# Rework of PSUM bank use and engine split: unit transposes over all eight banks, accumulator evacuation moved to ScalarE, aggregation starting on the score banks

A Trainium2 kernel in raw Bass, reviewed for correctness before it was run.

## The reference

~~~python
import numpy as np
import jax
import jax.numpy as jnp
def _softmax(x, axis=-1):
    return jax.nn.softmax(x, axis=axis)
def _gelu(x):
    return jax.nn.gelu(x, approximate=True)
def _silu(x):
    return jax.nn.silu(x)
def _sigmoid(x):
    return jax.nn.sigmoid(x)
def _layernorm(x, axis=-1, eps=1e-05):
    m = jnp.mean(x, axis=axis, keepdims=True)
    v = jnp.var(x, axis=axis, keepdims=True)
    return (x - m) / jnp.sqrt(v + eps)
def _scatter_add(tgt, idx, src, axis=0):
    return tgt.at[idx].add(src)
def _segment_sum(src, seg, n):
    return jax.ops.segment_sum(src, seg, n)
kernel_name = 'mk_adj_preln_d2_adj_r2_103d2d'
def setup_inputs(seed: int=0):
    np.random.seed(seed)
    _w = jnp.asarray
    def _rec_inputs():
        import jax
        import jax.numpy as jnp
        _gk = jax.random.key(seed)
        x = -0.000929 + 1 * jax.random.normal(jax.random.fold_in(_gk, 1), (4096, 128), jnp.float32)
        _w = (1.0 + jnp.arange(4096, dtype=jnp.float32)) ** (-0.5)
        _w = _w / _w.mean()
        _pij = jnp.clip(0.000976562 * _w[:, None] * _w[None, :], 0.0, 1.0)
        _a = jax.random.uniform(jax.random.fold_in(_gk, 2), (4096, 4096)) < _pij
        _a = jnp.logical_or(_a, jnp.eye(4096, dtype=bool))
        _af = _a.astype(jnp.float32)
        adj = _af
        return (x, adj)
    x, adj = _rec_inputs()
    def _L0_gnn_setup():
        import jax, jax.numpy as jnp
        import numpy as np
        N = 4096
        D = 128
        EDGE_P = 0.005
        key = jax.random.key(seed)
        kx, ka, kb = jax.random.split(key, 3)
        x = jax.random.normal(kx, (N, D), dtype=jnp.float32)
        adj = (jax.random.uniform(ka, (N, N)) < EDGE_P).astype(jnp.float32)
        adj = jnp.maximum(adj, jnp.eye(N, dtype=jnp.float32))
        beta = jax.random.uniform(kb, (1,), dtype=jnp.float32)
        return {'x': x, 'adj': adj, 'beta': beta}
    _L0_gnn_all = _L0_gnn_setup()
    _L0_gnn_in = {k: v for k, v in _L0_gnn_all.items() if k in ('beta',)}
    del _L0_gnn_all
    def _L1_gnn_setup():
        import jax, jax.numpy as jnp
        import numpy as np
        key = jax.random.key(seed)
        k1, k2, k3, k4 = jax.random.split(key, 4)
        n, in_dim, out_dim = (8192, 128, 128)
        h = jax.random.normal(k1, (n, in_dim), dtype=jnp.float32)
        adj = jax.random.uniform(k2, (n, n), dtype=jnp.float32)
        W_self = jax.random.normal(k3, (in_dim, out_dim), dtype=jnp.float32) * (1.0 / np.sqrt(in_dim))
        W_neigh = jax.random.normal(k4, (in_dim, out_dim), dtype=jnp.float32) * (1.0 / np.sqrt(in_dim))
        return {'h': h, 'adj': adj, 'W_self': W_self, 'W_neigh': W_neigh}
    _L1_gnn_all = _L1_gnn_setup()
    _L1_gnn_in = {k: v for k, v in _L1_gnn_all.items() if k in ('W_self', 'W_neigh')}
    del _L1_gnn_all
    return {'x': x, 'adj': adj, 'L0_gnn_beta': _L0_gnn_in['beta'], 'L1_gnn_W_self': _L1_gnn_in['W_self'], 'L1_gnn_W_neigh': _L1_gnn_in['W_neigh']}
def reference(x, adj, L0_gnn_beta, L1_gnn_W_self, L1_gnn_W_neigh):
    import jax
    import jax.numpy as jnp
    def _L0_gnn_ref(x, adj, beta):
        import jax, jax.numpy as jnp
        import numpy as np
        N = 4096
        D = 128
        EDGE_P = 0.005
        norm2 = jnp.linalg.norm(x, axis=1, keepdims=True)
        cos = beta[0] * (x @ x.T) / (norm2 @ norm2.T + 1e-07)
        masked = cos + (1.0 - adj) * -1000000000.0
        P = jax.nn.softmax(masked, axis=1)
        return P @ x
    def _L1_gnn_ref(h, adj, W_self, W_neigh):
        import jax, jax.numpy as jnp
        import numpy as np
        deg = jnp.clip(jnp.sum(adj, axis=1, keepdims=True), 1.0)
        h_neigh = adj @ h / deg
        return h @ W_self + h_neigh @ W_neigh
    h = jnp.maximum(_layernorm(x, axis=-1), 0.0)
    x = x + _L0_gnn_ref(h, adj, L0_gnn_beta)
    h = jnp.maximum(_layernorm(x, axis=-1), 0.0)
    x = x + _L1_gnn_ref(h, adj, L1_gnn_W_self, L1_gnn_W_neigh)
    return x
_drawn_inputs = setup_inputs
def setup_inputs(seed=0):
    import zlib
    import numpy as np
    out = dict(_drawn_inputs(seed))
    spreads = {}
    factors = {}
    for name, (base, spread) in spreads.items():
        noise = np.random.default_rng([zlib.crc32(name.encode()), seed]).standard_normal(out[name].shape)
        drawn = base * np.exp(spread * noise) if base else spread * noise
        out[name] = jnp.asarray(drawn.astype(out[name].dtype))
    for name, factor in factors.items():
        out[name] = (out[name] * factor).astype(out[name].dtype)
    return out
~~~

## The kernel before

This version passed the check below.

~~~python
import concourse.bass as bass
from concourse import mybir
from contextlib import ExitStack
def gnn_program(nc, x_in, adj_in, beta_in, w_self_in, w_neigh_in, out):
    fp32, fp16, bf16, fp8 = mybir.dt.float32, mybir.dt.float16, mybir.dt.bfloat16, mybir.dt.float8e4
    u8 = mybir.dt.uint8
    ALU, ACT = mybir.AluOpType, mybir.ActivationFunctionType
    N, D = x_in.shape
    P = 128
    T = N // P
    ROWS = 512
    TPS = ROWS // P
    NS = N // ROWS
    PAIRS = T // 2
    PIECES = PAIRS // 2
    PW = 4 * P
    UNROLL = 4
    WS = 1024.0
    HS = 256.0
    CREDIT_ADJ = 3
    E_BITS = 14
    LN2 = 0.6931471805599453
    MASK = 2.0 ** 30
    EPS = 1e-5
    FP8_ONE, FP8_MINUS_ONE = 0x38, 0xB8
    TW = 2 * D + 1
    x_v = x_in.rearrange("(t p) d -> p t d", p=P)
    out_v = out.rearrange("(t p) d -> p t d", p=P)
    adj_v = adj_in.rearrange("(t p) j -> p t j", p=P)
    ctx = ExitStack()
    with ctx:
        def sb(name, shape, dt):
            return ctx.enter_context(nc.sbuf_tensor(name, shape, dt))
        def sem(name):
            return ctx.enter_context(nc.semaphore(name))
        adj_tb = sb("adj_t", [P, NS * T * ROWS], u8)
        x_sb = sb("x_sb", [P, T * D], fp32)
        table = sb("table", [P, T * TW], fp16)
        unit_t = sb("unit_t", [P, 2 * N], fp16)
        stage = sb("stage", [P, 2 * TPS * PW], fp32)
        adjm1b = sb("adjm1", [P, 2 * TPS * 2 * P], u8)
        e_hi = sb("e_hi", [P, 2 * 2 * ROWS], fp16)
        e_lo = sb("e_lo", [P, 2 * 2 * ROWS], fp16)
        acc_sb = sb("acc_sb", [P, TPS * TW], fp32)
        small = sb("small", [P, 48], fp32)
        scales2 = sb("scales2", [P, 2 * T], fp32)
        mask_id = sb("mask_id", [P, P], bf16)
        mean_h = sb("mean_h", [P, D], fp32)
        zeros_w = sb("zeros_w", [P, P], fp16)
        ps = ctx.enter_context(nc.psum_tensor("ps", [P, 8, 512], fp32))
        adj_t = adj_tb[:, :].bitcast(fp8)
        adjm1 = adjm1b[:, :].bitcast(fp8)
        room = [0]
        def early(count, dt):
            size = count * (2 if dt == fp16 else 4)
            ap = adj_t[:, room[0]:room[0] + size].bitcast(dt)
            room[0] += size
            return ap
        u_f = early(T * D, fp32)
        h_f = early(T * D, fp32)
        stats = early(T * 6, fp32)
        mv = early(T * 2, fp32)
        ident = early(P, fp32)
        ones_w = early(P, fp16)
        var_e, rstd, scale_h, bias_h, norm2, norm2_g, rnorm = [early(T, fp32) for _ in range(7)]
        neg_half = small[:, 32:40]
        c_scale = small[:, 40:44]
        c_minus = small[:, 44:48]
        h2_f = unit_t[:, :].bitcast(fp32)
        room2 = [0]
        def late(count, dt):
            size = count * (2 if dt == fp16 else 4) // 4
            ap = stage[:, room2[0]:room2[0] + size]
            room2[0] += size
            return ap if dt == fp32 else ap.bitcast(dt)
        w_in = late(2 * D, fp32)
        w_hi, w_lo = late(2 * D, fp16), late(2 * D, fp16)
        ident2 = late(P, fp16)
        neigh = late(ROWS, fp32)
        neigh_p = late(2 * ROWS, fp16)
        parts_t = late(4 * ROWS, fp16)
        beta = small[:, 0:1]
        beta_s = small[:, 1:2]
        exp_scale = small[:, 2:3]
        exp_bias = small[:, 3:4]
        b_sq = small[:, 4:5]
        b_zero = small[:, 5:6]
        b_inv = small[:, 6:7]
        b_keep = small[:, 7:8]
        b_pos = small[:, 8:9]
        no_edge = small[:, 12:16]
        den_s = small[:, 16:20]
        rden = small[:, 20:24]
        stats2 = small[:, 24:30]
        mv2 = small[:, 30:32]
        mean2 = scales2[:, 0:T]
        var2 = scales2[:, T:2 * T]
        def post_bank(g):
            return 4 * (g % 2) if g < NS - 1 else 4 * ((g + 1) % 2)
        def tab(t, lo=0, hi=TW):
            return table[:, t * TW + lo:t * TW + hi]
        tab_v = table[:, :].rearrange("p (t w) -> p t w", w=TW)
        acc_v = acc_sb[:, :].rearrange("p (t w) -> p t w", w=TW)
        XP = 4
        TX = T // XP
        s_x = [sem(f"x_loaded{i}") for i in range(XP)]
        s_beta = sem("beta_loaded")
        s_w = sem("weights_loaded")
        s_stage = [sem(f"stage_loaded{i}") for i in range(2)]
        s_out = sem("out_stored")
        s_ident = sem("ident_ready")
        s_first = sem("constants_ready")
        s_maskid = sem("mask_identity_ready")
        s_step = sem("dve_step")
        s_var = sem("variance_ready")
        s_rstd = sem("rstd_ready")
        s_scales = sem("scales_ready")
        s_h = sem("h_ready")
        s_norm2 = sem("norm2_ready")
        s_rnorm = sem("rnorm_ready")
        s_unit = sem("unit_ready")
        s_tp = sem("transposed")
        s_uhi = sem("unit_hi_ready")
        s_ulo = sem("unit_lo_ready")
        s_hh = sem("table_high_by_gpsimd")
        s_hh_act = sem("table_high_by_scalar")
        s_tab = sem("table_ready")
        s_cs = sem("colsum_ready")
        s_adjm1 = sem("adjm1_ready")
        s_scores = sem("scores_ready")
        s_ehi = sem("exp_hi_ready")
        s_exp = sem("exp_ready")
        s_elo = sem("exp_lo_ready")
        s_adjt = sem("adj_t_ready")
        s_pvhi = sem("pv_high_done")
        s_pvlo = sem("pv_low_done")
        s_evac = sem("acc_evacuated")
        s_den = sem("denominator_step")
        s_rows = sem("rows_step")
        s_pool_waited = sem("pool_waited")
        s_dve_waited = sem("dve_waited")
        s_var2 = sem("variance2_ready")
        s_pool2 = sem("pool_step2")
        s_rs2 = sem("scales2_ready")
        s_h2 = sem("h2_ready")
        s_hh2 = sem("table2_high_ready")
        s_tab2 = sem("table2_ready")
        s_ident2 = sem("ident2_ready")
        s_agg = sem("agg_ready")
        s_aggden = sem("agg_step")
        s_neigh = sem("neigh_ready")
        s_wsplit = sem("weights_split")
        s_post_t = sem("post_transposed")
        s_post_c = sem("post_copied")
        s_post_m = sem("post_multiplied")
        s_res = sem("result_ready")
        RS = 8
        CREDIT = 2
        ONE = 1
        block = ctx.enter_context(nc.Block())
        @block.sync
        def _(sp):
            sp.dma_start(beta, beta_in.partition_broadcast(P)).then_inc(s_beta, 16)
            for i in range(XP):
                sp.dma_start(x_sb[:, i * TX * D:(i + 1) * TX * D].rearrange("p (t d) -> p t d", d=D),
                             x_v[:, TX * i:TX * (i + 1), :]).then_inc(s_x[i], 16)
            with sp.Fori(0, NS) as s:
                with sp.Fori(0, PIECES // 2) as q:
                    for i in range(2):
                        sp.wait_ge(s_adjm1, s * PAIRS + q * 4 + (2 * i - 4 + 2 + CREDIT_ADJ))
                        sp.dma_start(stage[:, i * TPS * PW:(i + 1) * TPS * PW].rearrange("p (t c) -> p t c", c=PW),
                                     adj_v[:, bass.ds(s * TPS, TPS), bass.ds(q * 2 * PW + i * PW, PW)]
                                     ).then_inc(s_stage[i], 16)
            sp.wait_ge(s_adjm1, NS * PAIRS + CREDIT_ADJ)
            sp.dma_start(w_in[:, 0:D], w_neigh_in).then_inc(s_w, 16)
            sp.dma_start(w_in[:, D:2 * D], w_self_in).then_inc(s_w, 16)
            for g in range(NS):
                sp.wait_ge(s_res, g + 1)
                sp.dma_start(out_v[:, g * TPS:(g + 1) * TPS, :],
                             x_sb[:, g * ROWS:(g + 1) * ROWS].rearrange("p (t d) -> p t d", d=D)).then_inc(s_out, 16)
            sp.wait_ge(s_out, 16 * NS)
        @block.gpsimd
        def _(pool):
            pool.memset(c_scale, HS).then_inc(s_first, 1)
            pool.memset(c_minus, -1.0).then_inc(s_first, 1)
            pool.memset(neg_half, -0.5).then_inc(s_first, 1)
            pool.memset(ident, 0.0).then_inc(s_ident, 1)
            pool.memset(ones_w, 1.0).then_inc(s_first, 1)
            pool.memset(zeros_w[:, :], 0.0).then_inc(s_first, 1)
            pool.memset(tab_v[:, :, 2 * D:TW], 1.0).then_inc(s_first, 1)
            pool.wait_ge(s_ident, 1)
            pool.affine_select(out=ident, in_=ident, compare_op=ALU.not_equal, fill=1.0, base=0,
                               pattern=[[-1, P]], channel_multiplier=1).then_inc(s_ident, 1)
            pool.wait_ge(s_first, 3)
            hv = h_f.rearrange("p (t d) -> p t d", d=D)
            def high_parts(g):
                pool.wait_ge(s_h, (g + 1) * TPS)
                pool.tensor_copy(tab_v[:, g * TPS:(g + 1) * TPS, D:2 * D], hv[:, g * TPS:(g + 1) * TPS, :]).then_inc(s_hh, 1)
            def low_parts(g):
                a, b = g * TPS, (g + 1) * TPS
                if g < 2:
                    pool.wait_ge(s_hh, g + 1)
                else:
                    pool.wait_ge(s_hh_act, g - 1)
                pool.tensor_tensor(tab_v[:, a:b, 0:D], hv[:, a:b, :], tab_v[:, a:b, D:2 * D], ALU.subtract
                                   ).then_inc(s_tab, 1)
            def inverse_std(i):
                part = slice(i * TX, (i + 1) * TX)
                pool.wait_ge(s_var, i + 1)
                pool.tensor_tensor(rstd[:, part], var_e[:, part], neg_half, ALU.pow).then_inc(s_rstd, 1)
            def inverse_norm(i):
                part = slice(i * TX, (i + 1) * TX)
                pool.wait_ge(s_norm2, i + 1)
                pool.tensor_tensor(rnorm[:, part], norm2_g[:, part], neg_half, ALU.pow).then_inc(s_rnorm, 1)
            inverse_std(0)
            inverse_std(1)
            inverse_std(2)
            inverse_norm(0)
            inverse_std(3)
            for i in range(1, XP):
                inverse_norm(i)
            def convert(u):
                slot, half = u // 2, u % 2
                src = stage[:, slot * TPS * PW:(slot + 1) * TPS * PW].rearrange("p (t c) -> p t c", c=PW)
                dst = adjm1b[:, half * TPS * 2 * P:(half + 1) * TPS * 2 * P].rearrange("p (t c) -> p t c", c=2 * P)
                pool.tensor_scalar(dst, src[:, :, half * 2 * P:(half + 1) * 2 * P], -FP8_MINUS_ONE, FP8_MINUS_ONE,
                                   ALU.mult, ALU.add).then_inc(s_adjm1, 1)
            def scales_of_x2(s):
                var, mean = var2[:, s * TPS:(s + 1) * TPS], mean2[:, s * TPS:(s + 1) * TPS]
                at = s * 3
                pool.wait_ge(s_var2, (s + 1) * TPS)
                pool.tensor_tensor(var, var, neg_half[:, 0:TPS], ALU.pow).then_inc(s_pool2, 1)
                pool.wait_ge(s_pool2, at + 1)
                pool.tensor_tensor(var, var, c_scale, ALU.mult).then_inc(s_pool2, 1)
                pool.wait_ge(s_pool2, at + 2)
                pool.tensor_tensor(mean, mean, var, ALU.mult).then_inc(s_pool2, 1)
                pool.wait_ge(s_pool2, at + 3)
                pool.tensor_tensor(mean, mean, c_minus, ALU.mult).then_inc(s_rs2, 1)
            for n in range(PAIRS):
                if n % 2 == 0:
                    pool.wait_ge(s_stage[n // 2 % 2], (n // UNROLL + 1) * 16)
                if n >= 2:
                    pool.wait_ge(s_scores, n - 1 + CREDIT)
                convert(n % UNROLL)
                if n == 1:
                    high_parts(0)
                    low_parts(0)
                    high_parts(1)
                    low_parts(1)
                elif n % 2 == 0 and 4 <= n + 2 < PAIRS:
                    low_parts(n // 2 + 1)
            for s in range(1, NS):
                with pool.Fori(0, PAIRS // UNROLL) as k:
                    for u in range(UNROLL):
                        if u % 2 == 0:
                            pool.wait_ge(s_stage[u // 2], (k + (s * (PIECES // 2) + 1)) * 16)
                        pool.wait_ge(s_scores, k * UNROLL + (s * PAIRS + u - 1 + CREDIT))
                        pool.sem_inc(s_pool_waited, 1)
                        convert(u)
                if s >= 2:
                    scales_of_x2(s - 2)
            scales_of_x2(NS - 2)
            pool.wait_ge(s_adjm1, NS * PAIRS + CREDIT_ADJ)
            pool.memset(ident2, 0.0).then_inc(s_ident2, 1)
            pool.wait_ge(s_ident2, 1)
            pool.affine_select(out=ident2, in_=ident2, compare_op=ALU.not_equal, fill=1.0, base=0,
                               pattern=[[-1, P]], channel_multiplier=1).then_inc(s_ident2, 1)
            scales_of_x2(NS - 1)
        @block.scalar
        def _(act):
            act.preload_act_table(ACT.Exp)
            def unit_high(g):
                act.wait_ge(s_tp, g + 1)
                act.activation(unit_t[:, g * ROWS:(g + 1) * ROWS], ps[:, 4 + g % 4, :], ACT.Copy).then_inc(s_uhi, 1)
            for i in range(XP):
                act.wait_ge(s_scales, i + 1)
                for t in range(i * TX, (i + 1) * TX):
                    act.activation(h_f[:, t * D:(t + 1) * D], x_sb[:, t * D:(t + 1) * D], ACT.Relu,
                                   bias=bias_h[:, t:t + 1], scale=scale_h[:, t:t + 1]).then_inc(s_h, 1)
                if i == XP - 1:
                    unit_high(0)
                    unit_high(1)
            hv = h_f.rearrange("p (t d) -> p t d", d=D)
            for g in range(2, NS):
                unit_high(g)
                if g == 2:
                    act.wait_ge(s_h, T)
                act.activation(tab_v[:, g * TPS:(g + 1) * TPS, D:2 * D], hv[:, g * TPS:(g + 1) * TPS, :], ACT.Copy
                               ).then_inc(s_hh_act, 1)
            with act.Fori(0, NS) as s:
                with act.Fori(0, PAIRS // UNROLL) as k:
                    for u in range(UNROLL):
                        n = s * PAIRS + k * UNROLL + u
                        bank = 4 + 2 * (u % 2)
                        hi = e_hi[:, (u % 2) * 2 * ROWS:(u % 2 + 1) * 2 * ROWS]
                        sc = ps[:, bank:bank + 2, :].rearrange("p a b -> p (a b)")
                        act.wait_ge(s_scores, n + 1 + CREDIT)
                        act.wait_ge(s_pvhi, n - 1 + CREDIT)
                        act.wait_ge(s_adjt, n - 1 + CREDIT)
                        act.activation(hi, sc, ACT.Exp, bias=exp_bias, scale=exp_scale).then_inc(s_ehi, 1)
                        act.activation(sc, sc, ACT.Exp, bias=exp_bias, scale=exp_scale).then_inc(s_exp, 1)
            for t in range(T):
                if t % TPS == 0:
                    act.wait_ge(s_rs2, t // TPS + 1)
                act.activation(h2_f[:, t * D:(t + 1) * D], x_sb[:, t * D:(t + 1) * D], ACT.Relu,
                               bias=mean2[:, t:t + 1], scale=var2[:, t:t + 1]).then_inc(s_h2, 1)
            for g in range(NS):
                b0 = post_bank(g)
                if g >= 1:
                    act.wait_ge(s_post_m, g)
                for i in range(2):
                    act.wait_ge(s_post_t, 2 * g + i + 1)
                    act.activation(parts_t[:, i * 2 * ROWS:(i + 1) * 2 * ROWS], ps[:, b0 + i, :].bitcast(fp16), ACT.Copy
                                   ).then_inc(s_post_c, 1)
        @block.vector
        def _(dve):
            steps = [0]
            def then(ins):
                steps[0] += 1
                ins.then_inc(s_step, 1)
                dve.wait_ge(s_step, steps[0])
            mv_v = mv.rearrange("p (t c) -> p t c", c=2)
            def variances(i):
                dve.wait_ge(s_x[i], 16)
                for t in range(i * TX, (i + 1) * TX):
                    last = dve.bn_stats(stats[:, t * 6:(t + 1) * 6], x_sb[:, t * D:(t + 1) * D])
                then(last)
                for t in range(i * TX, (i + 1) * TX):
                    last = dve.bn_aggr(mv[:, t * 2:(t + 1) * 2], stats[:, t * 6:(t + 1) * 6])
                then(last)
                dve.tensor_scalar(var_e[:, i * TX:(i + 1) * TX], mv_v[:, i * TX:(i + 1) * TX, 1], EPS, None,
                                  ALU.add).then_inc(s_var, 1)
            def scales(i):
                part = slice(i * TX, (i + 1) * TX)
                dve.wait_ge(s_rstd, i + 1)
                then(dve.tensor_scalar(scale_h[:, part], rstd[:, part], HS, None, ALU.mult))
                dve.scalar_tensor_tensor(bias_h[:, part], mv_v[:, part, 0], -1.0, scale_h[:, part],
                                         ALU.mult, ALU.mult).then_inc(s_scales, 1)
            def norms(i):
                part = slice(i * TX, (i + 1) * TX)
                for t in range(i * TX, (i + 1) * TX):
                    dve.wait_ge(s_h, t + 1)
                    last = dve.tensor_tensor_reduce(
                        out=u_f[:, t * D:(t + 1) * D], in0=h_f[:, t * D:(t + 1) * D], in1=h_f[:, t * D:(t + 1) * D],
                        scale=1.0, scalar=0.0, op0=ALU.mult, op1=ALU.add, accum_out=norm2[:, t:t + 1])
                then(last)
                dve.tensor_scalar(norm2_g[:, part], norm2[:, part], 1e-20, None, ALU.max).then_inc(s_norm2, 1)
            def units(i):
                dve.wait_ge(s_rnorm, i + 1)
                for t in range(i * TX, (i + 1) * TX):
                    dve.tensor_scalar(u_f[:, t * D:(t + 1) * D], h_f[:, t * D:(t + 1) * D], rnorm[:, t:t + 1], HS,
                                      ALU.mult, ALU.mult).then_inc(s_unit, 1)
            def unit_low(g):
                dve.wait_ge(s_uhi, g + 1)
                dve.tensor_tensor(unit_t[:, N + g * ROWS:N + (g + 1) * ROWS], ps[:, 4 + g % 4, :],
                                  unit_t[:, g * ROWS:(g + 1) * ROWS], ALU.subtract).then_inc(s_ulo, 1)
            dve.sem_inc(s_adjm1, CREDIT_ADJ)
            dve.sem_inc(s_pvhi, CREDIT)
            dve.sem_inc(s_pvlo, CREDIT)
            dve.sem_inc(s_adjt, CREDIT)
            dve.sem_inc(s_elo, CREDIT)
            dve.sem_inc(s_scores, CREDIT)
            dve.sem_inc(s_rows, TPS * RS)
            dve.wait_ge(s_beta, 16)
            then(dve.tensor_tensor(b_sq, beta, beta, ALU.mult))
            then(dve.tensor_scalar(b_zero, b_sq, 1e-36, 1e-18, ALU.is_le, ALU.mult))
            then(dve.tensor_scalar(b_keep, b_sq, 1e-36, None, ALU.is_gt))
            then(dve.scalar_tensor_tensor(beta_s, beta, b_keep, b_zero, ALU.mult, ALU.add))
            then(dve.reciprocal(b_inv, beta_s))
            then(dve.tensor_scalar(exp_scale, beta_s, 1.0 / (HS * HS), None, ALU.mult))
            then(dve.tensor_scalar(b_pos, beta, 0.0, None, ALU.max))
            then(dve.tensor_scalar(exp_bias, b_pos, -1.0, E_BITS * LN2, ALU.mult, ALU.add))
            dve.wait_ge(s_ident, 2)
            dve.tensor_scalar(mask_id[:, :], ident, b_inv, MASK * HS * HS, ALU.mult, ALU.mult).then_inc(s_maskid, 1)
            variances(0)
            variances(1)
            scales(0)
            variances(2)
            scales(1)
            norms(0)
            scales(2)
            variances(3)
            norms(1)
            scales(3)
            units(0)
            norms(2)
            units(1)
            norms(3)
            units(2)
            unit_low(0)
            unit_low(1)
            units(3)
            for g in range(2, NS):
                unit_low(g)
            dve.sem_inc(s_evac, ONE)
            def finish_rows(step, done, x_row, acc, at, mean_dst, var_dst):
                def after(i):
                    dve.wait_ge(s_rows, at + i)
                ne, den, r = no_edge[:, 0:1], den_s[:, 0:1], rden[:, 0:1]
                if step == 0:
                    dve.wait_ge(s_evac, done + ONE)
                    dve.tensor_scalar(ne, acc(2 * D, 1), 0.0, None, ALU.is_equal).then_inc(s_rows, 1)
                    after(1)
                    dve.scalar_tensor_tensor(den, acc(2 * D, 1), HS, ne, ALU.mult, ALU.add).then_inc(s_rows, 1)
                    after(2)
                    dve.reciprocal(r, den).then_inc(s_rows, 1)
                if step == 1:
                    after(3)
                    dve.scalar_tensor_tensor(x_row, acc(0, D), r, x_row, ALU.mult, ALU.add).then_inc(s_rows, 1)
                if step == 2:
                    after(4)
                    dve.scalar_tensor_tensor(x_row, acc(D, D), r, x_row, ALU.mult, ALU.add).then_inc(s_rows, 1)
                    after(5)
                    dve.scalar_tensor_tensor(x_row, mean_h[:, :], ne, x_row, ALU.mult, ALU.add).then_inc(s_rows, 1)
                if step == 3:
                    after(6)
                    dve.bn_stats(stats2, x_row).then_inc(s_rows, 1)
                    after(7)
                    dve.sem_inc(s_dve_waited, 1)
                    dve.bn_aggr(mv2, stats2).then_inc(s_rows, 1)
                    after(8)
                    dve.tensor_copy(mean_dst, mv2[:, 0:1])
                    dve.tensor_scalar(var_dst, mv2[:, 1:2], EPS, None, ALU.add).then_inc(s_var2, 1)
            with dve.Fori(0, NS) as s:
                with dve.Fori(0, PAIRS // UNROLL) as k:
                    for u in range(UNROLL):
                        n = s * PAIRS + k * UNROLL + u
                        bank = 4 + 2 * (u % 2)
                        sl = slice((u % 2) * 2 * ROWS, (u % 2 + 1) * 2 * ROWS)
                        dve.wait_ge(s_ehi, n + 1)
                        dve.tensor_scalar(adj_tb[:, bass.ds(s * T * ROWS + k * UNROLL * 2 * ROWS + u * 2 * ROWS, 2 * ROWS)],
                                          e_hi[:, sl], 0.0, FP8_ONE, ALU.is_gt, ALU.mult).then_inc(s_adjt, 1)
                        dve.wait_ge(s_exp, n + 1)
                        dve.wait_ge(s_pvlo, n - 1 + CREDIT)
                        dve.tensor_tensor(e_lo[:, sl], ps[:, bank:bank + 2, :].rearrange("p a b -> p (a b)"),
                                          e_hi[:, sl], ALU.subtract).then_inc(s_elo, 1)
                        with dve.If(s > 0):
                            prev = nc.s_assert_within(s - 1, 0, NS - 2,
                                skip_runtime_bounds_check_because="the branch is taken from the second supertile on")
                            finish_rows(u, s, x_sb[:, bass.ds(prev * ROWS + k * D, D)],
                                        lambda at, size: acc_sb[:, bass.ds(k * TW + at, size)],
                                        (s * TPS + k) * RS, mean2[:, bass.ds(prev * TPS + k, 1)],
                                        var2[:, bass.ds(prev * TPS + k, 1)])
                dve.wait_ge(s_pvlo, s * PAIRS + (PAIRS + CREDIT))
                dve.sem_inc(s_dve_waited, 1)
                with dve.If(s < 1):
                    dve.wait_ge(s_cs, 1)
                    dve.tensor_scalar(mean_h[:, :], ps[:, 0, 3 * D:4 * D], 1.0 / (HS * N), None, ALU.mult)
                dve.tensor_copy(acc_v, ps[:, 0:TPS, 0:TW]).then_inc(s_evac, 1)
            h2_v = h2_f.rearrange("p (t d) -> p t d", d=D)
            def second_table(g):
                a, b = g * TPS, (g + 1) * TPS
                dve.wait_ge(s_h2, (g + 1) * TPS)
                dve.tensor_copy(tab_v[:, a:b, D:2 * D], h2_v[:, a:b, :]).then_inc(s_hh2, 1)
                dve.wait_ge(s_hh2, g + 1)
                dve.tensor_tensor(tab_v[:, a:b, 0:D], h2_v[:, a:b, :], tab_v[:, a:b, D:2 * D], ALU.subtract
                                  ).then_inc(s_tab2, 1)
            last_rows = [x_sb[:, (T - TPS + t) * D:(T - TPS + t + 1) * D] for t in range(TPS)]
            second_table(0)
            dve.wait_ge(s_evac, NS + ONE)
            then(dve.tensor_scalar(no_edge, acc_v[:, :, 2 * D], 0.0, None, ALU.is_equal))
            then(dve.scalar_tensor_tensor(den_s, acc_v[:, :, 2 * D], HS, no_edge, ALU.mult, ALU.add))
            then(dve.reciprocal(rden, den_s))
            for t in range(TPS):
                last = dve.scalar_tensor_tensor(last_rows[t], acc_v[:, t, 0:D], rden[:, t:t + 1], last_rows[t],
                                                ALU.mult, ALU.add)
            then(last)
            second_table(1)
            for t in range(TPS):
                last = dve.scalar_tensor_tensor(last_rows[t], acc_v[:, t, D:2 * D], rden[:, t:t + 1], last_rows[t],
                                                ALU.mult, ALU.add)
            then(last)
            second_table(2)
            for t in range(TPS):
                last = dve.scalar_tensor_tensor(last_rows[t], mean_h[:, :], no_edge[:, t:t + 1], last_rows[t],
                                                ALU.mult, ALU.add)
            then(last)
            last_st = acc_sb[:, 0:TPS * 6]
            last_mv = acc_sb[:, TPS * 6:TPS * 8].rearrange("p (t c) -> p t c", c=2)
            for t in range(TPS):
                last = dve.bn_stats(last_st[:, t * 6:(t + 1) * 6], last_rows[t])
            then(last)
            for t in range(TPS):
                last = dve.bn_aggr(last_mv[:, t, :], last_st[:, t * 6:(t + 1) * 6])
            then(last)
            then(dve.tensor_copy(mean2[:, T - TPS:T], last_mv[:, :, 0]))
            dve.tensor_scalar(var2[:, T - TPS:T], last_mv[:, :, 1], EPS, None, ALU.add).then_inc(s_var2, TPS)
            for g in range(3, NS - 1):
                second_table(g)
            dve.wait_ge(s_w, 32)
            then(dve.tensor_scalar(w_hi, w_in, WS, None, ALU.mult))
            dve.scalar_tensor_tensor(w_lo, w_in, WS, w_hi, ALU.mult, ALU.subtract).then_inc(s_wsplit, 1)
            second_table(NS - 1)
            xg = x_sb[:, :].rearrange("p (g r) -> p g r", r=ROWS)
            for g in range(NS):
                b0 = 4 * (g % 2)
                dve.wait_ge(s_agg, g + 1)
                then(dve.tensor_scalar(den_s, ps[:, b0:b0 + 4, 2 * D], 1.0, None, ALU.max))
                then(dve.reciprocal(rden, den_s))
                for t in range(TPS):
                    last = dve.tensor_scalar(neigh[:, t * D:(t + 1) * D], ps[:, b0 + t, 0:D], rden[:, t:t + 1], None,
                                             ALU.mult)
                then(last)
                for t in range(TPS):
                    last = dve.scalar_tensor_tensor(neigh[:, t * D:(t + 1) * D], ps[:, b0 + t, D:2 * D],
                                                    rden[:, t:t + 1], neigh[:, t * D:(t + 1) * D], ALU.mult, ALU.add)
                then(last)
                then(dve.tensor_copy(neigh_p[:, 0:ROWS], neigh))
                dve.tensor_tensor(neigh_p[:, ROWS:2 * ROWS], neigh, neigh_p[:, 0:ROWS], ALU.subtract
                                  ).then_inc(s_neigh, 1)
                dve.wait_ge(s_post_m, g + 1)
                dve.scalar_tensor_tensor(xg[:, g, :], ps[:, post_bank(g) + 2, :], 1.0 / (HS * WS), xg[:, g, :],
                                         ALU.mult, ALU.add).then_inc(s_res, 1)
        @block.tensor
        def _(pe):
            pe.wait_ge(s_ident, 2)
            for g in range(NS):
                pe.wait_ge(s_unit, (g + 1) * TPS)
                if g >= 4:
                    pe.wait_ge(s_ulo, g - 3)
                for t in range(TPS):
                    at = (g * TPS + t) * D
                    last = pe.transpose(ps[:, 4 + g % 4, t * P:(t + 1) * P], u_f[:, at:at + D], ident)
                last.then_inc(s_tp, 1)
            pe.wait_ge(s_ulo, NS)
            pe.wait_ge(s_maskid, 1)
            def scores(s, pair, par, n):
                pe.wait_ge(s_elo, n - 1 + CREDIT)
                pe.wait_ge(s_adjm1, n + 1 + CREDIT_ADJ)
                for c in range(2):
                    dst = ps[:, 4 + 2 * par + c, :]
                    ch = pair * (2 * P) + c * P
                    hi_j, lo_j = unit_t[:, bass.ds(ch, P)], unit_t[:, bass.ds(N + ch, P)]
                    hi_i, lo_i = unit_t[:, bass.ds(s * ROWS, ROWS)], unit_t[:, bass.ds(N + s * ROWS, ROWS)]
                    pe.matmul(dst, lo_j, hi_i, start=True, stop=False)
                    pe.matmul(dst, hi_j, lo_i, start=False, stop=False)
                    pe.matmul(dst, hi_j, hi_i, start=False, stop=False)
                    for t in range(TPS):
                        at = (par * TPS + t) * 2 * P + c * P
                        last = pe.matmul(dst[:, t * P:(t + 1) * P], adjm1[:, at:at + P], mask_id[:, :],
                                         start=False, stop=(t == TPS - 1))
                last.then_inc(s_scores, 1)
            def attend(part, pair, par, n, end=False):
                high = part is e_hi
                lo = 0 if high else D
                if high:
                    pe.wait_ge(s_ehi, n + 1)
                else:
                    pe.wait_ge(s_elo, n + 1 + CREDIT)
                for c in range(2):
                    mov = table[:, bass.ds((pair * 2 + c) * TW + lo, TW - lo)]
                    for t in range(TPS):
                        at = par * 2 * ROWS + c * ROWS + t * P
                        last = pe.matmul(ps[:, t, lo:TW], part[:, at:at + P], mov, start=False, stop=end and c == 1)
                last.then_inc(s_pvhi if high else s_pvlo, 1)
            scores(0, 0, 0, 0)
            pe.wait_ge(s_first, 6)
            with pe.Fori(0, NS) as s:
                def body(k, first, end):
                    for u in range(UNROLL):
                        n = s * PAIRS + k * UNROLL + u
                        if not (end and u == UNROLL - 1):
                            scores(s, k * UNROLL + (u + 1), (u + 1) % 2, n + 1)
                        else:
                            with pe.If(s < NS - 1):
                                scores(nc.s_assert_within(s + 1, 1, NS - 1, skip_runtime_bounds_check_because=
                                    "the branch is not taken in the last supertile"), 0, 0, n + 1)
                        if first and u == 0:
                            pe.wait_ge(s_tab, 1)
                            pe.wait_ge(s_evac, s + ONE)
                            for t in range(TPS):
                                pe.matmul(ps[:, t, 0:TW], zeros_w[:, :], tab(0), start=True, stop=False)
                        if u % 2 == 0:
                            pe.wait_ge(s_tab, k * 2 + (u // 2 + 1))
                        attend(e_hi, k * UNROLL + u, u % 2, n)
                        if not (first and u == 0):
                            attend(e_lo, k * UNROLL + (u - 1), (u - 1) % 2, n - 1)
                    if end:
                        with pe.If(s < 1):
                            for t in range(T):
                                for lo in (0, D):
                                    last = pe.matmul(ps[:, 0, 3 * D:4 * D], ones_w[:, :], tab(t, lo, lo + D),
                                                     start=False, stop=False, skip_group_check=True)
                            last.then_inc(s_cs, 1)
                        attend(e_lo, PAIRS - 1, (PAIRS - 1) % 2, n, end=True)
                body(0, True, False)
                with pe.Fori(1, PAIRS // UNROLL - 1) as k:
                    body(k, False, False)
                body(PAIRS // UNROLL - 1, False, True)
            def post_transpose(g, which):
                if which == 0 and g == NS - 1:
                    pe.wait_ge(s_res, NS - 1)
                else:
                    pe.wait_ge(s_neigh, g + 1)
                dst = ps[:, post_bank(g) + which, :].bitcast(fp16)
                for part in range(2):
                    for t in range(TPS):
                        if which == 1:
                            src = neigh_p[:, part * ROWS + t * D:part * ROWS + (t + 1) * D]
                        else:
                            src = tab(g * TPS + t, D - part * D, 2 * D - part * D)
                        at = part * ROWS + t * P
                        last = pe.transpose(dst[:, at:at + P], src, ident2)
                last.then_inc(s_post_t, 1)
            def post_multiply(g, which):
                pe.wait_ge(s_post_c, 2 * g + which + 1)
                w = slice(D - which * D, 2 * D - which * D)
                for t in range(TPS):
                    at = which * 2 * ROWS + t * P
                    high, low = parts_t[:, at:at + P], parts_t[:, at + ROWS:at + ROWS + P]
                    for i, (a, b) in enumerate(((low, w_hi), (high, w_lo), (high, w_hi))):
                        last = pe.matmul(ps[:, post_bank(g) + 2, t * P:(t + 1) * P], a, b[:, w],
                                         start=(which == 0 and t == 0 and i == 0), stop=(which == 1 and i == 2),
                                         skip_group_check=True)
                if which == 1:
                    last.then_inc(s_post_m, 1)
            pe.wait_ge(s_evac, NS + ONE)
            pe.wait_ge(s_adjt, NS * PAIRS + CREDIT)
            for g in range(NS):
                if g >= 2:
                    pe.wait_ge(s_res, g - 1)
                for b in range(T):
                    if g == 0 and b % TPS == 0:
                        pe.wait_ge(s_tab2, b // TPS + 1)
                    for t in range(TPS):
                        at = (g * T + b) * ROWS + t * P
                        last = pe.matmul(ps[:, 4 * (g % 2) + t, 0:TW], adj_t[:, at:at + P], tab(b),
                                         start=(b == 0), stop=(b == T - 1))
                    if g >= 1 and b == T // 4:
                        if g == 1:
                            pe.wait_ge(s_ident2, 2)
                            pe.wait_ge(s_wsplit, 1)
                        post_transpose(g - 1, 0)
                        post_transpose(g - 1, 1)
                    if g >= 1 and b == T // 2:
                        post_multiply(g - 1, 0)
                        post_multiply(g - 1, 1)
                    if g == NS - 1 and b == T * 3 // 4:
                        post_transpose(g, 0)
                    if g == NS - 1 and b == T - 2:
                        post_multiply(g, 0)
                last.then_inc(s_agg, 1)
            post_transpose(NS - 1, 1)
            post_multiply(NS - 1, 1)
_INS = ["x", "adj", "L0_gnn_beta", "L1_gnn_W_self", "L1_gnn_W_neigh"]
def kernel(**inputs):
    import numpy as _np
    import concourse.bacc as _bacc
    from concourse import mybir as _mybir
    from concourse.bass_utils import run_bass_kernel_spmd as _run
    nc = _bacc.Bacc("TRN2", target_bir_lowering=False, num_devices=1)
    arrays, args = {}, []
    for name in _INS:
        a = _np.ascontiguousarray(inputs[name])
        arrays[f"in_{name}_dram"] = a
        args.append(nc.dram_tensor(f"in_{name}_dram", a.shape, _mybir.dt.from_np(a.dtype), kind="ExternalInput").ap())
    shape = inputs["x"].shape
    args.append(nc.dram_tensor("out_0_dram", shape, _mybir.dt.float32, kind="ExternalOutput").ap())
    gnn_program(nc, *args)
    r = _run(nc, [arrays], core_ids=[0])
    return r.results[0]["out_0_dram"]
~~~

## The change

The change shortens the serial stretches around the attention loop. The eight groups of unit-vector transposes each get their own PSUM bank, so the first scores wait on `s_ulo` for only two groups, with finer waits on `s_ulo` for the rest. Evacuation of the PV accumulator and the column mean moves from VectorE to ScalarE for all supertiles but the last. The second layer's aggregation starts on banks 4 to 7, so it need not wait for the last evacuation of banks 0 to 3.

~~~diff
--- before.py
+++ after.py
@@ -94,10 +94,14 @@
         stats2 = small[:, 24:30]
         mv2 = small[:, 30:32]
         mean2 = scales2[:, 0:T]
         var2 = scales2[:, T:2 * T]
+        def agg_bank(g):
+            return 4 * ((g + 1) % 2)
         def post_bank(g):
-            return 4 * (g % 2) if g < NS - 1 else 4 * ((g + 1) % 2)
+            return agg_bank(g) if g < NS - 1 else agg_bank(g + 1)
+        def transpose_bank(g):
+            return 4 + g if g < 4 else g - 4
         def tab(t, lo=0, hi=TW):
             return table[:, t * TW + lo:t * TW + hi]
         tab_v = table[:, :].rearrange("p (t w) -> p t w", w=TW)
         acc_v = acc_sb[:, :].rearrange("p (t w) -> p t w", w=TW)
@@ -124,9 +128,9 @@
         s_ulo = sem("unit_lo_ready")
         s_hh = sem("table_high_by_gpsimd")
         s_hh_act = sem("table_high_by_scalar")
         s_tab = sem("table_ready")
-        s_cs = sem("colsum_ready")
+        s_mean = sem("mean_h_ready")
         s_adjm1 = sem("adjm1_ready")
         s_scores = sem("scores_ready")
         s_ehi = sem("exp_hi_ready")
         s_exp = sem("exp_ready")
@@ -270,9 +274,10 @@
         def _(act):
             act.preload_act_table(ACT.Exp)
             def unit_high(g):
                 act.wait_ge(s_tp, g + 1)
-                act.activation(unit_t[:, g * ROWS:(g + 1) * ROWS], ps[:, 4 + g % 4, :], ACT.Copy).then_inc(s_uhi, 1)
+                act.activation(unit_t[:, g * ROWS:(g + 1) * ROWS], ps[:, transpose_bank(g), :], ACT.Copy
+                               ).then_inc(s_uhi, 1)
             for i in range(XP):
                 act.wait_ge(s_scales, i + 1)
                 for t in range(i * TX, (i + 1) * TX):
                     act.activation(h_f[:, t * D:(t + 1) * D], x_sb[:, t * D:(t + 1) * D], ACT.Relu,
@@ -298,8 +303,15 @@
                         act.wait_ge(s_pvhi, n - 1 + CREDIT)
                         act.wait_ge(s_adjt, n - 1 + CREDIT)
                         act.activation(hi, sc, ACT.Exp, bias=exp_bias, scale=exp_scale).then_inc(s_ehi, 1)
                         act.activation(sc, sc, ACT.Exp, bias=exp_bias, scale=exp_scale).then_inc(s_exp, 1)
+                with act.If(s < NS - 1):
+                    act.wait_ge(s_pvlo, s * PAIRS + (PAIRS + CREDIT))
+                    act.wait_ge(s_rows, s * (TPS * RS) + TPS * RS)
+                    act.activation(acc_v, ps[:, 0:TPS, 0:TW], ACT.Copy).then_inc(s_evac, 1)
+                with act.If(s < 1):
+                    act.activation(mean_h[:, :], ps[:, 0, 3 * D:4 * D], ACT.Copy, scale=1.0 / (HS * N)
+                                   ).then_inc(s_mean, 1)
             for t in range(T):
                 if t % TPS == 0:
                     act.wait_ge(s_rs2, t // TPS + 1)
                 act.activation(h2_f[:, t * D:(t + 1) * D], x_sb[:, t * D:(t + 1) * D], ACT.Relu,
@@ -351,9 +363,9 @@
                     dve.tensor_scalar(u_f[:, t * D:(t + 1) * D], h_f[:, t * D:(t + 1) * D], rnorm[:, t:t + 1], HS,
                                       ALU.mult, ALU.mult).then_inc(s_unit, 1)
             def unit_low(g):
                 dve.wait_ge(s_uhi, g + 1)
-                dve.tensor_tensor(unit_t[:, N + g * ROWS:N + (g + 1) * ROWS], ps[:, 4 + g % 4, :],
+                dve.tensor_tensor(unit_t[:, N + g * ROWS:N + (g + 1) * ROWS], ps[:, transpose_bank(g), :],
                                   unit_t[:, g * ROWS:(g + 1) * ROWS], ALU.subtract).then_inc(s_ulo, 1)
             dve.sem_inc(s_adjm1, CREDIT_ADJ)
             dve.sem_inc(s_pvhi, CREDIT)
             dve.sem_inc(s_pvlo, CREDIT)
@@ -440,24 +452,20 @@
                             finish_rows(u, s, x_sb[:, bass.ds(prev * ROWS + k * D, D)],
                                         lambda at, size: acc_sb[:, bass.ds(k * TW + at, size)],
                                         (s * TPS + k) * RS, mean2[:, bass.ds(prev * TPS + k, 1)],
                                         var2[:, bass.ds(prev * TPS + k, 1)])
-                dve.wait_ge(s_pvlo, s * PAIRS + (PAIRS + CREDIT))
-                dve.sem_inc(s_dve_waited, 1)
-                with dve.If(s < 1):
-                    dve.wait_ge(s_cs, 1)
-                    dve.tensor_scalar(mean_h[:, :], ps[:, 0, 3 * D:4 * D], 1.0 / (HS * N), None, ALU.mult)
-                dve.tensor_copy(acc_v, ps[:, 0:TPS, 0:TW]).then_inc(s_evac, 1)
             h2_v = h2_f.rearrange("p (t d) -> p t d", d=D)
             def second_table(g):
                 a, b = g * TPS, (g + 1) * TPS
                 dve.wait_ge(s_h2, (g + 1) * TPS)
                 dve.tensor_copy(tab_v[:, a:b, D:2 * D], h2_v[:, a:b, :]).then_inc(s_hh2, 1)
                 dve.wait_ge(s_hh2, g + 1)
                 dve.tensor_tensor(tab_v[:, a:b, 0:D], h2_v[:, a:b, :], tab_v[:, a:b, D:2 * D], ALU.subtract
                                   ).then_inc(s_tab2, 1)
+            second_table(0)
+            dve.wait_ge(s_pvlo, NS * PAIRS + CREDIT)
+            dve.tensor_copy(acc_v, ps[:, 0:TPS, 0:TW]).then_inc(s_evac, 1)
             last_rows = [x_sb[:, (T - TPS + t) * D:(T - TPS + t + 1) * D] for t in range(TPS)]
-            second_table(0)
             dve.wait_ge(s_evac, NS + ONE)
             then(dve.tensor_scalar(no_edge, acc_v[:, :, 2 * D], 0.0, None, ALU.is_equal))
             then(dve.scalar_tensor_tensor(den_s, acc_v[:, :, 2 * D], HS, no_edge, ALU.mult, ALU.add))
             then(dve.reciprocal(rden, den_s))
@@ -492,9 +500,9 @@
             dve.scalar_tensor_tensor(w_lo, w_in, WS, w_hi, ALU.mult, ALU.subtract).then_inc(s_wsplit, 1)
             second_table(NS - 1)
             xg = x_sb[:, :].rearrange("p (g r) -> p g r", r=ROWS)
             for g in range(NS):
-                b0 = 4 * (g % 2)
+                b0 = agg_bank(g)
                 dve.wait_ge(s_agg, g + 1)
                 then(dve.tensor_scalar(den_s, ps[:, b0:b0 + 4, 2 * D], 1.0, None, ALU.max))
                 then(dve.reciprocal(rden, den_s))
                 for t in range(TPS):
@@ -513,18 +521,14 @@
                                          ALU.mult, ALU.add).then_inc(s_res, 1)
         @block.tensor
         def _(pe):
             pe.wait_ge(s_ident, 2)
-            for g in range(NS):
+            def unit_transpose(g):
                 pe.wait_ge(s_unit, (g + 1) * TPS)
-                if g >= 4:
-                    pe.wait_ge(s_ulo, g - 3)
                 for t in range(TPS):
                     at = (g * TPS + t) * D
-                    last = pe.transpose(ps[:, 4 + g % 4, t * P:(t + 1) * P], u_f[:, at:at + D], ident)
+                    last = pe.transpose(ps[:, transpose_bank(g), t * P:(t + 1) * P], u_f[:, at:at + D], ident)
                 last.then_inc(s_tp, 1)
-            pe.wait_ge(s_ulo, NS)
-            pe.wait_ge(s_maskid, 1)
             def scores(s, pair, par, n):
                 pe.wait_ge(s_elo, n - 1 + CREDIT)
                 pe.wait_ge(s_adjm1, n + 1 + CREDIT_ADJ)
                 for c in range(2):
@@ -552,15 +556,25 @@
                     for t in range(TPS):
                         at = par * 2 * ROWS + c * ROWS + t * P
                         last = pe.matmul(ps[:, t, lo:TW], part[:, at:at + P], mov, start=False, stop=end and c == 1)
                 last.then_inc(s_pvhi if high else s_pvlo, 1)
+            EARLY = NS - 2
+            for g in range(EARLY):
+                unit_transpose(g)
+            pe.wait_ge(s_ulo, 2)
+            pe.wait_ge(s_maskid, 1)
             scores(0, 0, 0, 0)
+            for g in range(EARLY, NS):
+                unit_transpose(g)
+            pe.wait_ge(s_ulo, 4)
             pe.wait_ge(s_first, 6)
             with pe.Fori(0, NS) as s:
                 def body(k, first, end):
                     for u in range(UNROLL):
                         n = s * PAIRS + k * UNROLL + u
                         if not (end and u == UNROLL - 1):
+                            if u % 2 == 1:
+                                pe.wait_ge(s_ulo, k * 2 + ((u + 1) // 2 + 1))
                             scores(s, k * UNROLL + (u + 1), (u + 1) % 2, n + 1)
                         else:
                             with pe.If(s < NS - 1):
                                 scores(nc.s_assert_within(s + 1, 1, NS - 1, skip_runtime_bounds_check_because=
@@ -578,11 +592,10 @@
                     if end:
                         with pe.If(s < 1):
                             for t in range(T):
                                 for lo in (0, D):
-                                    last = pe.matmul(ps[:, 0, 3 * D:4 * D], ones_w[:, :], tab(t, lo, lo + D),
+                                    pe.matmul(ps[:, 0, 3 * D:4 * D], ones_w[:, :], tab(t, lo, lo + D),
                                                      start=False, stop=False, skip_group_check=True)
-                            last.then_inc(s_cs, 1)
                         attend(e_lo, PAIRS - 1, (PAIRS - 1) % 2, n, end=True)
                 body(0, True, False)
                 with pe.Fori(1, PAIRS // UNROLL - 1) as k:
                     body(k, False, False)
@@ -613,19 +626,20 @@
                                          start=(which == 0 and t == 0 and i == 0), stop=(which == 1 and i == 2),
                                          skip_group_check=True)
                 if which == 1:
                     last.then_inc(s_post_m, 1)
-            pe.wait_ge(s_evac, NS + ONE)
             pe.wait_ge(s_adjt, NS * PAIRS + CREDIT)
             for g in range(NS):
+                if g == 1:
+                    pe.wait_ge(s_evac, NS + ONE)
                 if g >= 2:
                     pe.wait_ge(s_res, g - 1)
                 for b in range(T):
                     if g == 0 and b % TPS == 0:
                         pe.wait_ge(s_tab2, b // TPS + 1)
                     for t in range(TPS):
                         at = (g * T + b) * ROWS + t * P
-                        last = pe.matmul(ps[:, 4 * (g % 2) + t, 0:TW], adj_t[:, at:at + P], tab(b),
+                        last = pe.matmul(ps[:, agg_bank(g) + t, 0:TW], adj_t[:, at:at + P], tab(b),
                                          start=(b == 0), stop=(b == T - 1))
                     if g >= 1 and b == T // 4:
                         if g == 1:
                             pe.wait_ge(s_ident2, 2)
~~~

## The check

The check is the build for the chip, then a run in the instruction-level simulator with its race detector on. The run must end, and the outputs must be finite and agree with the reference within bounds. The ways it can end:

A. it passes
B. a data race: two accesses to the same memory (SBUF, PSUM or DRAM) that nothing orders, a PSUM bank conflict among them
C. a semaphore race: a wait that different increments can meet, or an increment or clear that is not ordered with a wait and can change what the wait sees
D. deadlock or hang: instructions wait on each other for ever, whether the build finds the cycle, the simulator stops, or the run times out
E. NaN or inf turns up in an output or on the way
F. wrong values: finite, but they differ from the reference by more than the check allows
G. a read of memory that was never written or still holds another tile's data, or an access out of bounds
H. the build refuses the kernel: no space, an operand or instruction that the hardware rules do not allow, or a check of the builder such as low-precision accumulation
I. the chip stops the program with an error

## The review, before the run

**Unit transposes.** `transpose_bank` gives banks 4,5,6,7,0,1,2,3, so each group has a fresh bank.
- `scores(0, 0, 0, 0)` writes banks 4 and 5 after `pe.wait_ge(s_ulo, 2)`, and pair 1 writes banks 6 and 7 after `pe.wait_ge(s_ulo, 4)`. Both are safe.
- Pair 4k+u+1 reads unit group (4k+u+1)//2. The waits give 2k+2 at u=1 and 2k+3 at u=3, at most 8, which is exact.
- `u_f` lies under `adj_t`. VectorE writes there only after `unit_low(7)`, which follows all eight transposes. Safe.

**Banks 0 to 3 at s=0.** The zeroing matmuls overwrite banks that `unit_low(4..7)` read. PE has waited only for `s_ulo` 4. The rest hangs on `s_evac` 1, raised by `dve.sem_inc(s_evac, ONE)` after the last `unit_low`. That is a sequencer increment. The Trainium skill's page "PSUM — Partial Sum Buffer" says such an increment follows dispatch, not completion. `unit_low(7)` streams 512 columns of bank 3 and may still be running. The old code had `pe.wait_ge(s_ulo, NS)`, so this increment ordered nothing then. Doubtful.

**Banks 0 to 3 between supertiles.** ScalarE runs `act.activation(acc_v, ps[:, 0:TPS, 0:TW], ACT.Copy).then_inc(s_evac, 1)`. Only afterwards, at s=0, does it read `ps[:, 0, 3 * D:4 * D]` into `mean_h`.
- At s=1 PE passes `pe.wait_ge(s_evac, s + ONE)` with value 2 and issues a `start=True` matmul into bank 0, columns 0 to 256.
- The mean read covers columns 384 to 511 of the same bank and the same partitions.
- Before the zeroing, PE waits on `s_elo` 18, `s_adjm1` 21, `s_tab` and `s_evac` 2. None of these comes after the mean read.
- The first wait that implies it is `s_ehi` 17, in the `attend` after the zeroing.
- The values survive, because the start flag clears bits and not data. But a PE write and a ScalarE read of one bank are unordered, and the skill's PSUM page counts that as a collision even for disjoint columns.
- The old code read the mean first and put the increment on the later copy.

**`mean_h`.** Nobody waits on `s_mean`. VectorE first reads it at n=18, after `s_ehi` 19, and ScalarE completes in order. Safe.

**`acc_sb` reuse.** ScalarE waits `s_rows` for 32s+32. The credit is 32 and each supertile from s=1 adds 4×8, so s=1 needs 64. All VectorE reads are covered.

**`s_evac` counts.** One credit, seven from ScalarE and one from VectorE make 9. PE needs up to 8 in the loop and 9 before g=1. Exact.

**Deadlock.** ScalarE's wait for 16s+18 on `s_pvlo` needs only exps that it has already issued. PE's next scores need `s_elo` 17 and 18, both available. No cycle.

**`second_table(0)` before the last `s_pvlo` wait.** It overwrites table tiles 0 to 3. At n=127 VectorE waited for `s_pvlo` 128, so 126 low attends are done. Pairs 0 and 1 of s=7 are n=112 and 113. Safe.

**Aggregation banks.** g=0 uses banks 4 to 7 after PE has waited for `s_elo` 130. g=1 uses banks 0 to 3 after `s_evac` 9. `post_bank(7)` is 4 while g=7 aggregates in 0 to 3, and `post_transpose` waits `s_res` 7. The swap is consistent in all three engines.

**Column sum.** The zeroing matmul clears bank 0's bits, so the first column-sum matmul overwrites the old transpose data. Safe.

**Build and numerics.** ScalarE reads four banks through a 3-D pattern into fp32 SBUF and scales a Copy by an immediate. Arithmetic is otherwise unchanged.

Least trust: the `mean_h` read placed after the evacuation's increment, followed by the `sem_inc` on `s_evac`. Both are unordered accesses to PSUM banks.

Chances: A 23%, B 66%, C 2%, D 3%, E 1%, F 2%, G 1%, H 1%, I 1%.

Forecast: B

## The result

The version failed with a data race.

~~~text
PsumBankConflict: PSUM bank conflict (core 0): PE WRITE(ps) and the earlier DVE READ(ps) both use PSUM bank 0, partitions 0-31, and nothing orders them: the earlier instruction is DVE instruction #190 and engine PE is only synchronized with DVE instructions through #189. Two engines may not access one 2048-byte PSUM bank within the same 32-partition quadrant at the same time, reads included and whether or not their bytes overlap (here partitions 0-127 on DVE and 0-127 on PE): the bank is one single-ported RAM per partition and the hardware does not arbitrate. On trn2 the NEFF runs to completion and NRT reports TRAINIUM_NC_ERROR_TYPE_PSUM_COLLISION (NRT_EXEC_COMPLETED_WITH_ERR, code 1004), a colliding read can return corrupted data and a colliding Activation or DVE write is mostly dropped; measured for every pairing of a PE write, an Activation read or write and a DVE read or write in one block, clean across quadrants and across banks. Order the two with a semaphore wait, or put them on different banks. (neuron-cc's scheduler fences such pairs, in a pass concourse does not run; Tile serializes the accesses to each PSUM bank.)
Prior Instruction I-980 : DVE TensorTensor wait:S[unit_hi_ready]>=5 out=[dt.float16@unit_t_set+6144:[[8192, 128], [1, 512]]] in=[dt.float32@ps_set:[[4096, 128], [1, 512]], dt.float16@unit_t_set+2048:[[8192, 128], [1, 512]]] op=AluOpType.subtract  update:S[unit_lo_ready]++1
Current Instruction I-1543 :  PE Matmult wait:S[acc_evacuated]>=R[PE_tmp_1540] out=[dt.float32@ps_set:[[4096, 128], [1, 257]]] in=[dt.float16@table_set:[[8224, 128], [1, 257]], dt.float16@zeros_w_set:[[128, 128], [1, 128]]] start_tensor_calc=True stop_tensor_calc=False tile_size=(128, 128) tile_position=(0, 0) 
~~~

## The repair

A later version passed the same check. Against the failing version:

~~~diff
--- before.py
+++ after.py
@@ -129,7 +129,7 @@
         s_hh = sem("table_high_by_gpsimd")
         s_hh_act = sem("table_high_by_scalar")
         s_tab = sem("table_ready")
-        s_mean = sem("mean_h_ready")
+        s_act_waited = sem("act_waited")
         s_adjm1 = sem("adjm1_ready")
         s_scores = sem("scores_ready")
         s_ehi = sem("exp_hi_ready")
@@ -307,10 +307,10 @@
                 with act.If(s < NS - 1):
                     act.wait_ge(s_pvlo, s * PAIRS + (PAIRS + CREDIT))
                     act.wait_ge(s_rows, s * (TPS * RS) + TPS * RS)
+                    act.sem_inc(s_act_waited, 1)
+                    with act.If(s < 1):
+                        act.activation(mean_h[:, :], ps[:, 0, 3 * D:4 * D], ACT.Copy, scale=1.0 / (HS * N))
                     act.activation(acc_v, ps[:, 0:TPS, 0:TW], ACT.Copy).then_inc(s_evac, 1)
-                with act.If(s < 1):
-                    act.activation(mean_h[:, :], ps[:, 0, 3 * D:4 * D], ACT.Copy, scale=1.0 / (HS * N)
-                                   ).then_inc(s_mean, 1)
             for t in range(T):
                 if t % TPS == 0:
                     act.wait_ge(s_rs2, t // TPS + 1)
@@ -581,6 +581,7 @@
                                     "the branch is not taken in the last supertile"), 0, 0, n + 1)
                         if first and u == 0:
                             pe.wait_ge(s_tab, 1)
+                            pe.wait_ge(s_ulo, NS)
                             pe.wait_ge(s_evac, s + ONE)
                             for t in range(TPS):
                                 pe.matmul(ps[:, t, 0:TW], zeros_w[:, :], tab(0), start=True, stop=False)
~~~

## Which parts matter

Each of these was run through the same check:

- only the part of the repair at lines 584 to 584 (from `pe.wait_ge(s_evac, s + ONE)`) of the failing version: failed with a data race ("PsumBankConflict: PSUM bank conflict (core 0): PE WRITE(ps) and the earlier Activation READ(ps) both use PSUM bank 0, partitions 0-31, and nothing orders them: the earlier instruction is Activation instruction #80 and engine PE is only synchronized with Activation instructions through #79. Two engines may not access one 2048-byte PSUM bank within the same 32-partition quadrant at the same time, reads included and whether or not their bytes overlap (here partitions 0-127 on Activation and 0-127 on PE): the bank is one single-ported RAM per partition and t")
- the repair without its part at lines 584 to 584 (from `pe.wait_ge(s_evac, s + ONE)`) of the failing version: failed with a data race, as before

## Why

**The reported pair.** The earlier instruction is a VectorE subtract that waits for `unit_hi_ready` >= 5 and writes `unit_t` from element 6144. Since 6144 = 4096 + 4 × 512, it is `unit_low(4)`. `transpose_bank(4)` is 0, so it reads all of PSUM bank 0. The later instruction is a PE matmul with `zeros_w` into bank 0, 257 columns wide, with the start flag. It is the first of the zeroing matmuls under `if first and u == 0:`.

**The trip.** It is s=0. In that supertile's later trips PE runs `pe.wait_ge(s_ulo, k * 2 + ((u + 1) // 2 + 1))`, which reaches 8 at k=3, u=1. By s=1 PE is therefore ordered after every `unit_low`.

**Why nothing orders them.**
- Before the zeroing at s=0, the strongest wait of PE on `s_ulo` is `pe.wait_ge(s_ulo, 4)`. The score call at u=0 adds none, because the new wait runs only for odd u.
- The fourth increment comes from `unit_low(3)`, the VectorE instruction just before `unit_low(4)`. That fits "only synchronized with DVE instructions through #189" against instruction #190.
- `pe.wait_ge(s_evac, s + ONE)` asks for 1, which `dve.sem_inc(s_evac, ONE)` supplies. That increment follows the `unit_low` loop in code, but it hangs on no VectorE instruction and does not mark completion of `unit_low(4)` to `unit_low(7)`.
- The other waits (`s_elo`, `s_adjm1`, `s_first`, `s_tab`) are met by the initial credit or by GpSimd work that does not depend on `unit_low(4)`; those on `s_ident`, `s_unit` and `s_maskid` are met by GpSimd work or by VectorE work that stands before it.

The old code used banks 4 to 7 for the transposes and had `pe.wait_ge(s_ulo, NS)` ahead of the first scores. The change moved groups 4 to 7 onto the accumulator's banks 0 to 3 and removed that wait. By the same count `unit_low(5)` to `unit_low(7)` are unordered too, on banks 1 to 3; the message names one pair.

**The second fault.** ScalarE signals `s_evac` on the accumulator copy and only then reads `ps[:, 0, 3 * D:4 * D]` into `mean_h`. PE at s=1 needs `s_evac` 2, which that copy supplies, so its zeroing of bank 0 is not ordered after the mean read. With only the `s_ulo` line added, the run fails on an Activation read of bank 0, instruction #80, with PE synchronized through #79. Counting ScalarE work gives 32 Relu, 8 `unit_high`, 6 table copies and 32 Exp, which is 78. The copy is then 79 and the mean read 80.

**The repair.**
- `pe.wait_ge(s_ulo, NS)` before the zeroing waits for an increment carried by `unit_low(7)` itself. It cures the reported race, and the repair without it fails with a data race as before.
- Moving the `mean_h` activation ahead of the copy puts `s_evac` on the later instruction, so PE's wait covers both reads. The run with only the `s_ulo` line shows that a further change is needed, and this move fits its message.

Both are real orderings, and the full repair passes. Removing `s_mean` orders nothing, since nobody waited on it.

**Not settled.** Nobody is shown waiting on `s_act_waited`. Its `act.sem_inc` stands between the waits and the nested `act.If`, perhaps to give those waits an instruction before the branch. No run isolates it. The second message is cut off before its operands, so the mean read rests on the count and on the bank.

## On a chip

The fault can do harm on a chip: the Trainium skill's page "PSUM — Partial Sum Buffer" says that two engines on one bank and quadrant at once raise a collision error, and that colliding reads mostly get wrong data. By the code, a zeroing matmul that ran early enough would also overwrite columns 0 to 256 of a bank that `unit_low` has yet to read. How often the accesses would overlap in time is not shown.

## The review in hindsight

The forecast of B was right, and the review found both faults that the runs show. The deciding step was to ask what each increment of `s_evac` hangs on: "That is a sequencer increment" for the first, and "Only afterwards, at s=0, does it read" for the mean.

One step was weaker than its own evidence. The review had counted that "PE has waited only for `s_ulo` 4", and had named `unit_low(4..7)` as the readers, yet its example of what may still be running was only `unit_low(7)` on bank 3, and it closed with "Doubtful". With `s_evac` ordering nothing, the same count leaves `unit_low(4)` to `unit_low(7)` all unordered, beginning with bank 0, where the tool stopped.

It also gave the most distrust to the `mean_h` read. That pair can arise only at the zeroing of s=1, while the `sem_inc` pair arises at s=0 and was reported first. Finally, "The values survive" holds only for overwriting, and the review's next sentence does name the collision; the page that the review cites says that a colliding read can return wrong data.

## What to carry to other kernels

When a change removes a broad wait, look for every later access that silently relied on it, and check that the increment behind each remaining wait implies the completion of the instruction it is meant to cover. A bare `sem_inc` placed after engine work, with no wait on that work and no explicit drain between, does not order that work. When evacuation moves to another engine, check that the release hangs on that engine's last read of the bank and that readers on other engines are waited for too, and compare PSUM accesses by bank and quadrant, not by column. After the first race is cured, run again, since a second may have stood behind it.
